# A change to a kernel

A Trainium2 kernel in Tile. Each change is traced through the code before it is run; then its result is given, and at the end why.

## The inputs

From the reference program:

~~~python
kernel_name = 'mk_xattn_seq_d1_seqx_r4_c0a098'
~~~

The reference program's inputs, by name, type and shape:

~~~text
x: float32 [2, 1024, 256]
ctx_768: float32 [2, 154, 192]
L0_xattn_ln1_g: float32 [256]
L0_xattn_ln1_b: float32 [256]
L0_xattn_ln2_g: float32 [256]
L0_xattn_ln2_b: float32 [256]
L0_xattn_ln3_g: float32 [256]
L0_xattn_ln3_b: float32 [256]
L0_xattn_sa_wq: float32 [256, 1024]
L0_xattn_sa_wk: float32 [256, 1024]
L0_xattn_sa_wv: float32 [256, 1024]
L0_xattn_sa_wo: float32 [1024, 256]
L0_xattn_sa_bo: float32 [256]
L0_xattn_ca_wq: float32 [256, 1024]
L0_xattn_ca_wk: float32 [192, 1024]
L0_xattn_ca_wv: float32 [192, 1024]
L0_xattn_ca_wo: float32 [1024, 256]
L0_xattn_ca_bo: float32 [256]
L0_xattn_ff_w1: float32 [256, 2048]
L0_xattn_ff_b1: float32 [2048]
L0_xattn_ff_w2: float32 [1024, 256]
L0_xattn_ff_b2: float32 [256]
~~~

## The kernel

This version passes the check below.

~~~python
from contextlib import ExitStack
import concourse.bass as bass
import concourse.tile as tile
from concourse import mybir
from concourse.masks import make_identity
from concourse._compat import with_exitstack
F32 = mybir.dt.float32
AF = mybir.ActivationFunctionType
ALU = mybir.AluOpType
AX = mybir.AxisListType
P = 128
EPS = 1e-5
@with_exitstack
def tile_transformer_block(ctx: ExitStack, tc: tile.TileContext, a: dict, out: bass.AP):
    nc = tc.nc
    x, cond = a["x"], a["ctx_768"]
    w = {k[len("L0_xattn_"):]: v for k, v in a.items() if k.startswith("L0_xattn_")}
    B, S, D = x.shape
    T, DC = cond.shape[1:]
    DA = w["sa_wq"].shape[1]
    DF = w["ff_w2"].shape[0]
    DH = 64
    NPAIR = DA // (2 * DH)
    HP = NPAIR // 2
    NT = S // P
    GT = 4
    NG = NT // GT
    NC = D // P
    CC = DC // 2
    KP = T // 2
    KB = 32
    NB = -(-T // KB)
    VC = 2 * P
    HB = 512
    QG = 2 * KB
    NM = P // QG
    QH = S // 2
    GH = QH // QG
    NK = HB // KB
    TG = HB // T
    NF = DF // P
    SH = GH // 2
    TF = 2
    LAG = SH // 2
    scale = DH ** -0.5
    const = ctx.enter_context(tc.tile_pool(name="const", bufs=1))
    one = ctx.enter_context(tc.tile_pool(name="one", bufs=1))
    wpool = ctx.enter_context(tc.tile_pool(name="w", bufs=2))
    p2 = ctx.enter_context(tc.tile_pool(name="p2", bufs=2))
    small = ctx.enter_context(tc.tile_pool(name="small", bufs=4))
    pt_ = ctx.enter_context(tc.tile_pool(name="pt", bufs=2))
    pp_ = ctx.enter_context(tc.tile_pool(name="pp", bufs=6))
    ps_s = ctx.enter_context(tc.tile_pool(name="ps_s", bufs=2, space=bass.MemoryType.PSUM))
    ps_m = ctx.enter_context(tc.tile_pool(name="ps_m", bufs=2, space=bass.MemoryType.PSUM))
    ps_o = ctx.enter_context(tc.tile_pool(name="ps_o", bufs=2, space=bass.MemoryType.PSUM))
    def mm_tile(name):
        return ps_m.tile([P, HB], F32, tag="mm", name=name)
    def sum_tile(name):
        return ps_o.tile([P, HB], F32, tag="po", name=name)
    xt = {
        (b, g): const.tile([P, GT, D], F32, tag=f"x{b}{g}", name=f"x{b}{g}")
        for b in range(B) for g in range(NG)
    }
    def load_x(queue, b, t):
        queue.dma_start(
            out=xt[b, t // GT][:, t % GT:t % GT + 2, :],
            in_=x[b, t * P:(t + 2) * P, :].rearrange("(t p) d -> p t d", p=P),
        )
    names = ["ln1_g", "ln1_b", "ln2_g", "ln2_b", "ln3_g", "ln3_b", "ff_b1"]
    n_rows = sum(w[n].shape[0] // P for n in names)
    cols = const.tile([P, n_rows], F32, tag="cols", name="cols")
    row_of, r = {}, 0
    for n in names:
        k = w[n].shape[0] // P
        row_of[n] = r
        if n.startswith("ln1"):
            nc.scalar.dma_start(out=cols[:, r:r + k], in_=w[n].rearrange("(r p) -> p r", p=P))
            n_cols = r + k
        r += k
    rows = pp_.tile([n_rows - n_cols, P], F32, tag="P", name="rows")
    for t in range(0, NT, 2):
        load_x(nc.scalar if t % 4 else nc.sync, 0, t)
    bias = {}
    def load_bias(n):
        bias[n] = one.tile([P, D], F32, tag="bias", name=n)
        nc.sync.dma_start(out=bias[n], in_=w[n].partition_broadcast(P))
    def load_rows(pool, tag, name, src, p, queue=nc.sync):
        c = src.shape[0] // p
        t = pool.tile([p, c, src.shape[1]], F32, tag=tag, name=name)
        queue.dma_start(out=t, in_=src.rearrange("(c p) f -> p c f", p=p))
        return t
    def load_slice(name, c0, n, p):
        return load_rows(wpool, name[3:], f"{name}_{c0}", w[name][:, c0:c0 + n], p)
    wsl, wo = {}, {}
    def load_pair(kind, pr):
        p = P if kind == "sa" else CC
        wsl[kind, pr, "q"] = load_slice(kind + "_wq", pr * P, P, P)
        wsl[kind, pr, "k"] = load_slice(kind + "_wk", pr * P, P, p)
        if kind == "sa":
            wsl[kind, pr, "v"] = load_slice(kind + "_wv", pr * P, P, p)
        elif pr % 2 == 0:
            wsl[kind, pr, "v"] = load_slice(kind + "_wv", pr * P, VC, p)
    def load_out(kind, queue=nc.sync):
        wo[kind] = load_rows(const, "wo", kind + "_wo", w[kind + "_wo"], P, queue)
    load_pair("sa", 0)
    for n in names[2:]:
        k = w[n].shape[0] // P
        nc.sync.dma_start(
            out=rows[row_of[n] - n_cols:row_of[n] - n_cols + k, :],
            in_=w[n].rearrange("(r p) -> r p", p=P),
        )
    cn = []
    for b in range(B):
        cn.append(pp_.tile([KP, 2, DC], F32, tag="P", name=f"cn{b}"))
        nc.sync.dma_start(out=cn[b], in_=cond[b].rearrange("(t p) d -> p t d", p=KP))
    load_bias("sa_bo")
    power = const.tile([P, 2], F32, tag="power", name="power")
    nc.gpsimd.memset(power, -0.5)
    ident = const.tile([P, P], F32, tag="ident", name="ident")
    make_identity(nc, ident)
    ctxT = const.tile([CC, 2, B * T], F32, tag="ctxT", name="ctxT")
    def turn_rows():
        pt = spare["bank"]("p_rows")
        nc.tensor.transpose(
            pt[:, :n_rows - n_cols], rows, ident[:n_rows - n_cols, :n_rows - n_cols]
        )
        return lambda: nc.scalar.copy(cols[:, n_cols:], pt[:, :n_rows - n_cols])
    def turn_context(b):
        pc = spare["bank"](f"pc{b}")
        for c in range(2):
            for i in range(2):
                nc.tensor.transpose(
                    pc[:CC, c * T + i * KP:c * T + (i + 1) * KP],
                    cn[b][:, i, c * CC:(c + 1) * CC], ident[:KP, :KP],
                )
        return lambda: nc.scalar.copy(
            ctxT[:, :, b * T:(b + 1) * T], pc[:CC, :2 * T].rearrange("p (c k) -> p c k", c=2)
        )
    hT, vs, qk, oT = {}, {}, {}, {}
    spare = {"bank": mm_tile, "out": mm_tile}
    added = set()
    def norm_pieces(kind, b, first=False):
        ln = {"sa": "ln1", "ca": "ln2", "ff": "ln3"}[kind]
        g0, b0 = row_of[ln + "_g"], row_of[ln + "_b"]
        st = {}
        def stats(t):
            if t == 0:
                st["hT"] = hT[kind, b] = p2.tile([P, NC, S], F32, tag="hT", name=f"hT_{ln}_{b}")
            if t % 2 == 0:
                st["mv", t] = small.tile([P, 2, 2], F32, tag="mv", name=f"mv_{ln}_{b}_{t}")
            s6 = small.tile([P, 6], F32, tag="st", name=f"st_{ln}_{b}_{t}")
            nc.vector.bn_stats(s6, xt[b, t // GT][:, t % GT, :])
            nc.vector.bn_aggr(st["mv", t // 2 * 2][:, t % 2, :], s6)
        def deviation(t):
            mv = st["mv", t]
            var = small.tile([P, 2], F32, tag="var", name=f"var_{ln}_{b}_{t}")
            (nc.vector if first else nc.gpsimd).tensor_scalar(
                var, mv[:, :, 1], EPS, 1.0, op0=ALU.add, op1=ALU.mult
            )
            rstd = small.tile([P, 2], F32, tag="rstd", name=f"rstd_{ln}_{b}_{t}")
            nc.gpsimd.tensor_tensor(rstd, var, power, ALU.pow)
            st["rstd", t] = rstd
        def normalize(t):
            rstd = st["rstd", t]
            off = small.tile([P, 2], F32, tag="off", name=f"off_{ln}_{b}_{t}")
            nc.vector.scalar_tensor_tensor(
                off, st["mv", t][:, :, 0], -1.0, rstd, op0=ALU.mult, op1=ALU.mult
            )
            pool, tag = (one, "xn") if narrow(kind, b) and not first else (pp_, "P")
            xn = st["xn", t] = pool.tile([P, 2, D], F32, tag=tag, name=f"xn_{ln}_{b}_{t}")
            for i in range(2):
                nc.scalar.activation(
                    xn[:, i, :], xt[b, t // GT][:, t % GT + i, :], AF.Identity,
                    bias=off[:, i:i + 1], scale=rstd[:, i:i + 1],
                )
        def turn(t):
            ph = spare["bank"](f"ph_{ln}_{b}_{t}").rearrange("p (c n) -> p c n", c=NC)
            for i in range(2):
                for c in range(NC):
                    nc.tensor.transpose(
                        ph[:, c, i * P:(i + 1) * P], st["xn", t][:, i, c * P:(c + 1) * P], ident
                    )
            def store():
                for c in range(NC):
                    own = st["hT"][:, c, t * P:(t + 2) * P]
                    gain, shift = cols[:, g0 + c:g0 + c + 1], cols[:, b0 + c:b0 + c + 1]
                    if first:
                        nc.vector.tensor_scalar(
                            own, ph[:, c, :], gain, shift, op0=ALU.mult, op1=ALU.add
                        )
                    else:
                        nc.scalar.activation(
                            own, ph[:, c, :], AF.Identity, bias=shift, scale=gain
                        )
            return store
        return (
            [lambda t=t: stats(t) for t in range(NT)],
            *([lambda t=t, f=f: f(t) for t in range(0, NT, 2)] for f in (deviation, normalize, turn)),
        )
    def narrow(kind, b):
        return kind == "sa" or kind == "ca" and b < B - 1
    def add_biases(kind, b):
        bo = {"sa": "sa_bo", "ca": "ca_bo", "ff": "ff_b2"}[kind]
        def add(t):
            xs = xt[b, t // GT][:, t % GT, :]
            nc.gpsimd.tensor_tensor(xs, xs, bias[bo], ALU.add)
        later.extend(lambda t=t: add(t) for t in range(NT))
        if b == B - 1 and kind != "ff":
            later.append(lambda: load_bias({"sa": "ca_bo", "ca": "ff_b2"}[kind]))
    def norm_beside(kind, b):
        after = {"sa": None, "ca": "sa", "ff": "ca"}[kind]
        stats, deviation, normalize, turn = norm_pieces(kind, b)
        n = 1 if narrow(kind, b) else 2
        lag = {}
        for fns, first in ((turn, 3), (stats, 0), (deviation, 1), (normalize, 2)):
            for i, fn in enumerate(fns):
                t = i if fns is stats else 2 * i + 1
                lag.setdefault(first + t // n, []).append((fn, fns is turn))
        for k in range(NT // n + 3):
            tiles = range(k * n, min((k + 1) * n, NT))
            needs = [(after, b, half, t) for half in range(2) for t in tiles if after]
            def step(fns=lag[k]):
                done = [fn() for fn, _ in fns]
                return next((fn for fn in done if fn), None)
            side.append((any(turns for _, turns in lag[k]), needs, step))
        side.append((False, (), lambda: add_biases(kind, b)))
    def project_half(dst, name, wt, h, n, mul=None):
        pq = mm_tile(f"p{name}_{n}")
        for c in range(NC):
            nc.tensor.matmul(
                pq, lhsT=wt[:, c, :], rhs=h[:, c, n * HB:(n + 1) * HB],
                start=(c == 0), stop=(c == NC - 1),
            )
        if mul is None:
            dk = dst.rearrange("p (h n j) -> p n h j", h=2, j=KB)[:, n * NK // 2:(n + 1) * NK // 2]
            return lambda: nc.scalar.copy(dk, pq.rearrange("p (n h j) -> p n h j", h=2, j=KB))
        return lambda: nc.scalar.activation(dst[:, n * HB:(n + 1) * HB], pq, AF.Copy, scale=mul)
    def project_self_values(v, wt, h, b, pr, n):
        pv = mm_tile(f"pv_sa{b}_{pr}_{n}")
        for i in range(GT):
            for c in range(NC):
                nc.tensor.matmul(
                    pv[:, i * P:(i + 1) * P], lhsT=h[:, c, (n * GT + i) * P:(n * GT + i + 1) * P],
                    rhs=wt[:, c, :],
                    start=(c == 0), stop=(c == NC - 1),
                )
        own = slice(n * GT, (n + 1) * GT)
        def store():
            nc.scalar.copy(v[:, own, 0, :], pv.rearrange("p (t d) -> p t d", d=P))
            nc.sync.dma_start(out=v[:QG, own, 1, :], in_=v[QG:, own, 0, :])
            nc.sync.dma_start(out=v[QG:, own, 1, :], in_=v[:QG, own, 0, :])
        return store
    def self_pieces(b, pr):
        t = {}
        def start():
            t["h"] = hT["sa", b]
            t["q"] = p2.tile([P, S], F32, tag="QT", name=f"q_sa{b}_{pr}")
            t["k"] = p2.tile([P, S], F32, tag="KT", name=f"k_sa{b}_{pr}")
            t["v"] = pt_.tile([P, NT, 2, P], F32, tag="V", name=f"v_sa{b}_{pr}")
            qk["sa", b, pr] = (t["q"], t["k"], t["v"])
        def q(n):
            if n == 0:
                start()
            return project_half(t["q"], f"q_sa{b}_{pr}", wsl["sa", pr, "q"], t["h"], n, scale)
        def k(n):
            return project_half(t["k"], f"k_sa{b}_{pr}", wsl["sa", pr, "k"], t["h"], n)
        def v(n):
            return project_self_values(t["v"], wsl["sa", pr, "v"], t["h"], b, pr, n)
        return [lambda f=f, n=n: f(n) for f in (q, k, v) for n in range(2)]
    def out_piece(kind, b, half, t):
        o = oT[kind, b, half]
        py = spare["out"](f"py_{kind}{b}_{half}_{t}")
        for i in range(HP):
            nc.tensor.matmul(
                py[:, :D], lhsT=o[:, i, t * P:(t + 1) * P], rhs=wo[kind][:, half * HP + i, :],
                start=(i == 0), stop=(i == HP - 1),
            )
        xs = xt[b, t // GT][:, t % GT, :]
        def add():
            nc.vector.tensor_tensor(xs, py[:, :D], xs, ALU.add)
            added.add((kind, b, half, t))
        add.adds = True
        return add
    def scores(u, q, k, g):
        sc = ps_s.tile([P, 2, HB], F32, tag="s", name=f"s_{u}")
        for a4 in range(4):
            a2, h = divmod(a4, 2)
            for j in range(2):
                r = slice(j * DH, (j + 1) * DH)
                c = g * QG + a2 * KB
                nc.tensor.matmul(
                    sc[a4 * KB:(a4 + 1) * KB, j, :], lhsT=q[r, c:c + KB],
                    rhs=k[r, h * HB:(h + 1) * HB], start=True, stop=True,
                    tile_position=(j * DH, a4 * KB),
                )
        return sc
    def exponents(u, sc, st, i):
        pr = pp_.tile([P, 2, HB], F32, tag="P", name=f"p_{u}")
        for j in range(2):
            nc.scalar.activation(
                pr[:, j, :], sc[:, j, :], AF.Exp, bias=st[:, 0, 0, i, j:j + 1],
                accum_out=st[:, 0, 1, i, j:j + 1],
            )
        return pr
    def exchange(st):
        for a4 in range(4):
            o4 = a4 ^ 1
            nc.sync.dma_start(
                out=st[a4 * KB:(a4 + 1) * KB, 1], in_=st[o4 * KB:(o4 + 1) * KB, 0]
            )
    def join(u, st):
        dd = small.tile([P, 2, 4], F32, tag="dd", name=f"dd_{u}")
        neg = st[:, :, 0].rearrange("p s i j -> p s (i j)")
        nc.gpsimd.tensor_tensor(dd[:, 0, :], neg[:, 1, :], neg[:, 0, :], ALU.subtract)
        nc.gpsimd.tensor_tensor(dd[:, 1, :], neg[:, 0, :], neg[:, 1, :], ALU.subtract)
        nc.gpsimd.tensor_scalar(dd, dd, 0.0, 1.0, op0=ALU.min, op1=ALU.mult)
        ee = small.tile([P, 2, 4], F32, tag="ee", name=f"ee_{u}")
        nc.scalar.activation(ee, dd, AF.Exp)
        zz = small.tile([P, 2, 4], F32, tag="zz", name=f"zz_{u}")
        nc.gpsimd.tensor_tensor(zz, ee, st[:, :, 1].rearrange("p s i j -> p s (i j)"), ALU.mult)
        den = small.tile([P, 4], F32, tag="den", name=f"den_{u}")
        nc.gpsimd.tensor_tensor(den, zz[:, 0, :], zz[:, 1, :], ALU.add)
        return ee, den
    def weigh(po, v, pT, t):
        for e in range(2):
            for a2 in range(2):
                r = slice(a2 * QG, (a2 + 1) * QG)
                n = 2 * t + (e ^ a2)
                for j in range(2):
                    nc.tensor.matmul(
                        po[a2][j * DH:(j + 1) * DH, :QH // 2],
                        lhsT=v[r, t, e, j * DH:(j + 1) * DH], rhs=pT[r, j * NK + n, :],
                        start=(t == 0 and e == 0), stop=(t == NT - 1 and e == 1),
                        tile_position=(a2 * QG, j * DH),
                    )
    work, outs = [], []
    side, lates = [], []
    stores, adds = [], []
    later = []
    def run(piece):
        done = piece()
        if done is not None:
            (adds if getattr(done, "adds", False) else stores).append(done)
    def flush(queue):
        for fn in queue:
            fn()
        queue.clear()
    def run_work(n, n_side, bank=None, n_sum=0):
        for _ in range(min(n, len(work))):
            run(work.pop(0))
            n -= 1
        for _ in range(min(n_side, len(side))):
            needs_bank, needs, fn = side[0]
            if needs_bank and not bank and n == 0 or not added.issuperset(needs):
                break
            if needs_bank and not bank:
                n -= 1
            spare["bank"] = bank or mm_tile
            run(fn)
            side.pop(0)
        for i in range(min(n + n_sum, len(outs))):
            spare["out"] = mm_tile if i < n else sum_tile
            run(outs.pop(0))
    def out_pieces(kind, b, half, tiles):
        outs.extend(lambda t=t: out_piece(kind, b, half, t) for t in tiles)
    units = [(b, pr) for b in range(B) for pr in range(NPAIR)]
    NU = len(units)
    SA = 2 * SH * NU
    joins, groups, halves = [], [], {}
    def scale_groups(u, st, members):
        ee, den = join(u, st)
        def reciprocals():
            rd = small.tile([P, 4], F32, tag="rd", name=f"rd_{u}")
            nc.vector.reciprocal(rd, den)
            for i, pr in enumerate(members):
                for j in range(2):
                    c = 2 * i + j
                    nc.gpsimd.tensor_scalar(
                        pr[:, j, :], pr[:, j, :], rd[:, c:c + 1], ee[:, 0, c:c + 1],
                        op0=ALU.mult, op1=ALU.mult,
                    )
                groups.append(pr)
        return reciprocals
    def turn_groups(p):
        h, g = divmod(p, SH)
        if g == 0:
            halves[h] = pt_.tile([P, 2 * NK, QH // 2], F32, tag="pT", name=f"pT_{h}")
        for i in range(2):
            c = (2 * g + i) * KB
            nc.vector.transpose(
                halves[h][:, :, c:c + KB], groups.pop(0).rearrange("p j (n k) -> p (j n) k", k=KB)
            )
    def self_values(h, part):
        b, pr = units[h // 2]
        if part == 0:
            halves[h, "po"] = [sum_tile(f"po_{h}_{a2}") for a2 in range(2)]
            if pr % HP == 0 and h % 2 == 0:
                oT["sa", b, pr // HP] = pt_.tile([P, HP, S], F32, tag="oT", name=f"o_sa{b}_{pr}")
        po = halves[h, "po"]
        for t in range(NT // 2 * part, NT // 2 * (part + 1)):
            weigh(po, qk["sa", b, pr][2], halves[h], t)
        if part == 0:
            return None
        dst = oT["sa", b, pr // HP][:, pr % HP, (h % 2) * QH:(h % 2 + 1) * QH]
        def store():
            for a2 in range(2):
                nc.scalar.copy(
                    dst.rearrange("p (g a i) -> p g a i", a=2, i=KB)[:, :, a2, :],
                    po[a2][:, :QH // 2].rearrange("p (g i) -> p g i", i=KB),
                )
        return store
    def self_first(p):
        b, pr = units[p // (2 * SH)]
        g = p % (2 * SH)
        q, k, _ = qk["sa", b, pr]
        st = small.tile([P, 2, 2, 2, 2], F32, tag="st8", name=f"st_{p}")
        sc = [scores(f"{p}_{i}", q, k, 2 * g + i) for i in range(2)]
        for i in range(2):
            nc.vector.tensor_reduce(st[:, 0, 0, i, :], sc[i], AX.X, ALU.max, negate=True)
        def then():
            members = [exponents(f"{p}_{i}", sc[i], st, i) for i in range(2)]
            late = scale_groups(*joins.pop(0)) if joins else None
            exchange(st)
            joins.append((p, st, members))
            return late
        return then
    held = []
    def self_beside(ui):
        if ui + 2 >= NU:
            load_pair("ca", ui + 2 - NU)
        elif ui > 0:
            load_pair("sa", units[ui + 2][1])
        nxt = self_pieces(*units[ui + 1]) if ui + 1 < NU else cross_pieces(*units[0])
        if ui + 1 < NU:
            work.extend(nxt)
        else:
            work.extend(nxt[:2])
            held.extend(nxt[2:])
        if HP <= ui < NU - 2:
            ob, oh = divmod((ui - HP) // HP, 2)
            t0 = (ui % HP) * 2
            out_pieces("sa", ob, oh, (t0, t0 + 1))
        if ui == 1:
            norm_beside("sa", 1)
        if ui == NPAIR + HP:
            norm_beside("ca", 0)
    def self_drain(p):
        late = scale_groups(*joins.pop(0)) if joins else None
        if p - LAG < SA:
            turn_groups(p - LAG)
        if late:
            late()
        h, hg = divmod(p, SH)
        if hg >= LAG and h - 1 < 2 * NU:
            run(lambda: self_values(h - 1, hg - LAG))
    CG = [(t, min(TG, NT - t)) for t in range(0, NT, TG)]
    CA = len(CG) * NU
    crossed, pTc = {}, {}
    def cross_pieces(b, pr):
        t = {}
        def q(n):
            if n == 0:
                t["q"] = p2.tile([P, S], F32, tag="QT", name=f"q_ca{b}_{pr}")
                t["k"] = p2.tile([P, S], F32, tag="KT", name=f"k_ca{b}_{pr}")
                qk["ca", b, pr] = (t["q"], t["k"])
            return project_half(t["q"], f"q_ca{b}_{pr}", wsl["ca", pr, "q"], hT["ca", b], n, scale)
        def keys():
            pk = mm_tile(f"pk_ca{b}_{pr}")
            for c in range(2):
                nc.tensor.matmul(
                    pk[:, :T], lhsT=wsl["ca", pr, "k"][:, c, :],
                    rhs=ctxT[:, c, b * T:(b + 1) * T], start=(c == 0), stop=(c == 1),
                )
            return lambda: nc.scalar.copy(t["k"][:, :T], pk[:, :T])
        def values():
            v = vs["ca", b, pr // 2] = pt_.tile([P, NM + 1, VC], F32, tag="V", name=f"v_ca{b}_{pr}")
            nc.gpsimd.memset(v[:, NM, :], 0.0)
            pv = mm_tile(f"pv_ca{b}_{pr}")
            m = T - P
            for n, rows_ in ((0, P), (1, m)):
                for c in range(2):
                    nc.tensor.matmul(
                        pv[:rows_, n * VC:(n + 1) * VC],
                        lhsT=ctxT[:, c, b * T + n * P:b * T + n * P + rows_],
                        rhs=wsl["ca", pr, "v"][:, c, :], start=(c == 0), stop=(c == 1),
                    )
            def store():
                for n in range(NM):
                    own = slice(n * QG, (n + 1) * QG)
                    nc.scalar.copy(v[own, n, :], pv[own, :VC])
                nc.scalar.copy(v[:m, NM, :], pv[:m, VC:])
                later.insert(0, lambda: [
                    nc.sync.dma_start(
                        out=v[(1 - n) * QG:(2 - n) * QG, n, :], in_=v[n * QG:(n + 1) * QG, n, :])
                    for n in range(NM)
                ])
                later.insert(1, lambda: [
                    nc.sync.dma_start(out=v[a4 * KB:a4 * KB + m, NM, :], in_=v[:m, NM, :])
                    for a4 in range(1, P // KB)
                ])
            return store
        return [lambda: q(0), lambda: q(1), keys] + ([values] if pr % 2 == 0 else [])
    def cross_first(c):
        ui, n = divmod(c, len(CG))
        b, pr = units[ui]
        t0, nt = CG[n]
        q, k = qk["ca", b, pr]
        k = k[:, :T]
        sc = ps_s.tile([P, 2, HB], F32, tag="s", name=f"sc_{c}")
        for i in range(nt):
            for j in range(2):
                r = slice(j * DH, (j + 1) * DH)
                nc.tensor.matmul(
                    sc[:, j, i * T:(i + 1) * T], lhsT=q[r, (t0 + i) * P:(t0 + i + 1) * P],
                    rhs=k[r, :], start=True, stop=True,
                )
        neg = small.tile([P, 2, TG], F32, tag="neg", name=f"neg_{c}")
        nc.vector.tensor_reduce(
            neg[:, :, :nt], sc[:, :, :nt * T].rearrange("p j (i k) -> p j i k", k=T), AX.X, ALU.max,
            negate=True,
        )
        def then():
            pr_ = pp_.tile([P, 2, TG, NB * KB], F32, tag="P", name=f"p_{c}")
            nc.gpsimd.memset(pr_[:, :, :, T:], 0.0)
            den = small.tile([P, 2, TG], F32, tag="den", name=f"den_{c}")
            for j in range(2):
                for i in range(nt):
                    nc.scalar.activation(
                        pr_[:, j, i, :T], sc[:, j, i * T:(i + 1) * T], AF.Exp,
                        bias=neg[:, j, i:i + 1], accum_out=den[:, j, i:i + 1],
                    )
            def late():
                rden = small.tile([P, 2, TG], F32, tag="rden", name=f"rden_{c}")
                nc.vector.reciprocal(rden[:, :, :nt], den[:, :, :nt])
                for j in range(2):
                    for i in range(nt):
                        nc.gpsimd.tensor_scalar(
                            pr_[:, j, i, :T], pr_[:, j, i, :T], rden[:, j, i:i + 1], 1.0,
                            op0=ALU.mult, op1=ALU.mult,
                        )
                crossed[c] = pr_
            return late
        return then
    def cross_turn(c):
        ui, n = divmod(c, len(CG))
        t0, nt = CG[n]
        pr_ = crossed.pop(c)
        for j in range(2):
            nc.vector.transpose(
                pTc["ring"][:, ui % 3, :, j, t0 * KB:(t0 + nt) * KB].rearrange(
                    "p n (i q) -> p i n q", q=KB),
                pr_[:, j, :nt, :].rearrange("p i (n k) -> p i n k", k=KB),
            )
    def cross_regroup(c):
        for a2 in range(2):
            ui, n = divmod(c - len(CG) - 2 - a2, len(CG))
            if n != 0 or not 0 <= ui < NU:
                continue
            for a4 in range(P // KB):
                half, e = divmod(a4, 2)
                own = slice(a4 * KB, (a4 + 1) * KB)
                src = slice((2 * half + a2) * KB, (2 * half + a2 + 1) * KB)
                blocks = pTc["ring"][src, ui % 3, :2 * NM].rearrange("p (m e) j q -> p m e (j q)", e=2)
                nc.sync.dma_start(
                    out=pTc["pairs"][own, a2].rearrange("p m j q -> p m (j q)"), in_=blocks[:, :, e])
    def cross_values(ui, a2):
        b, pr = units[ui]
        v, v0 = vs["ca", b, pr // 2], pr % 2 * P
        if a2 == 0 and pr % HP == 0:
            oT["ca", b, pr // HP] = pt_.tile([P, HP, S], F32, tag="oT", name=f"o_ca{b}_{pr}")
        quarters = (a2, 2 + a2)
        po = {a4: sum_tile(f"poc_{ui}_{a4}") for a4 in quarters}
        for m in range(NM + 1):
            for a4 in quarters:
                r0, n = (a4 // 2 * QG, QG) if m < NM else (a4 * KB, KB)
                r = slice(r0, r0 + n)
                for j in range(2):
                    nc.tensor.matmul(
                        po[a4][j * DH:(j + 1) * DH, :NT * KB],
                        lhsT=v[r, m, v0 + j * DH:v0 + (j + 1) * DH],
                        rhs=pTc["pairs"][r, a2, m, j] if m < NM else
                        pTc["ring"][r, ui % 3, NB - 1, j, :],
                        start=(m == 0), stop=(m == NM),
                        tile_position=(r0, j * DH),
                    )
        dst = oT["ca", b, pr // HP][:, pr % HP, :].rearrange(
            "p (t a q) -> p t a q", a=P // KB, q=KB)
        def store():
            for a4 in quarters:
                nc.vector.tensor_copy(
                    dst[:, :, a4, :], po[a4][:, :NT * KB].rearrange("p (t q) -> p t q", q=KB)
                )
        return store
    def cross_beside(ui):
        if ui + 2 < NU:
            load_pair("ca", units[ui + 2][1])
        if ui + 1 < NU:
            pieces = cross_pieces(*units[ui + 1])
            work.extend(pieces[:3])
            held.extend(pieces[3:])
        if ui == 3:
            norm_beside("ca", B - 1)
        if ui > HP + 1:
            ob, oh = divmod((ui - HP - 2) // HP, 2)
            t0 = ((ui - HP - 2) % HP) * 2
            out_pieces("ca", ob, oh, (t0, t0 + 1))
        if ui == NPAIR + HP + 1:
            norm_beside("ff", 0)
    def cross_drain(c):
        n = c - 2
        if 0 <= n < CA:
            cross_turn(n)
    def cross_weigh(c):
        for part in range(2):
            ui, n = divmod(c - len(CG) - 4 - part, len(CG))
            if n == 0 and 0 <= ui < NU:
                run(lambda: cross_values(ui, part))
    NBL = NT // TF
    FF = B * NBL * NF
    gated, sums = [], {}
    def hold_gated():
        wf = pt_.tile([P, 2 * NK, QH // 2], F32, tag="pT", name="wf").rearrange("p a b -> p (a b)")
        n1, n2 = NC * 2 * DF, NF * D
        w1 = wf[:, :n1].rearrange("p (c f) -> p c f", c=NC)
        w2 = wf[:, n1:n1 + n2].rearrange("p (f d) -> p f d", f=NF)
        pTc["pairs"] = wf[:, n1 + n2:n1 + n2 + 2 * NM * 2 * NT * KB].rearrange(
            "p (a m j q) -> p a m j q", a=2, m=NM, j=2)
        def part1(c, f):
            nc.sync.dma_start(out=w1[:, c, f:f + HB], in_=w["ff_w1"][c * P:(c + 1) * P, f:f + HB])
        def part2(f):
            nc.sync.dma_start(
                out=w2[:, f:f + 2, :],
                in_=w["ff_w2"][f * P:(f + 2) * P, :].rearrange("(f p) d -> p f d", p=P),
            )
        later.extend(
            lambda c=c, f=f: part1(c, f) for c in range(NC) for f in range(0, 2 * DF, HB))
        later.extend(lambda f=f: part2(f) for f in range(0, NF, 2))
        return w1, w2
    def gate_slot(k):
        blk, f = divmod(k, NF)
        b, t0 = divmod(blk * TF, NT)
        b1 = row_of["ff_b1"]
        h = hT["ff", b]
        if f == 0:
            sums[blk, "u"] = pt_.tile([P, NF, TF * P], F32, tag="V", name=f"u{blk}")
        pa = ps_s.tile([P, 2, HB], F32, tag="s", name=f"pa{k}")
        for half in (1, 0):
            for c in range(NC):
                nc.tensor.matmul(
                    pa[:, half, :TF * P],
                    lhsT=w1[:, c, half * DF + f * P:half * DF + (f + 1) * P],
                    rhs=h[:, c, t0 * P:(t0 + TF) * P], start=(c == 0), stop=(c == NC - 1),
                )
        gate = pp_.tile([P, TF * P], F32, tag="P", name=f"gate{k}")
        nc.scalar.activation(
            gate, pa[:, 1, :TF * P], AF.Gelu, bias=cols[:, b1 + NF + f:b1 + NF + f + 1]
        )
        nc.vector.scalar_tensor_tensor(
            sums[blk, "u"][:, f, :], pa[:, 0, :TF * P], cols[:, b1 + f:b1 + f + 1], gate,
            op0=ALU.add, op1=ALU.mult,
        )
        gated.append(k)
    def sum_slot():
        k = gated.pop(0)
        blk, f = divmod(k, NF)
        b, t0 = divmod(blk * TF, NT)
        if f == 0:
            sums[blk] = [sum_tile(f"pf{blk}_{i}") for i in range(TF)]
        for i in range(TF):
            nc.tensor.matmul(
                sums[blk][i][:, :D], lhsT=sums[blk, "u"][:, f, i * P:(i + 1) * P], rhs=w2[:, f, :],
                start=(f == 0), stop=(f == NF - 1),
            )
        if f < NF - 1:
            return None
        def store():
            for i in range(TF):
                t = t0 + i
                xs = xt[b, t // GT][:, t % GT, :]
                nc.vector.tensor_tensor(xs, sums[blk][i][:, :D], xs, ALU.add)
            t = t0 % GT
            nc.sync.dma_start(
                out=out[b, t0 * P:(t0 + TF) * P, :].rearrange("(t p) d -> p t d", p=P),
                in_=xt[b, t0 // GT][:, t:t + TF, :],
            )
        return store
    with tc.manual_schedule():
        stats, deviation, normalize, turn = norm_pieces("sa", 0, True)
        q0, q1, k0, k1, *values = self_pieces(*units[0])
        spare["bank"] = sum_tile
        def emit(*pieces):
            for piece in pieces:
                run(piece)
            flush(stores)
        warm = sum_tile("warm")
        for _ in range(26):
            nc.tensor.transpose(warm[:, :P], ident, ident)
        emit(stats[0], stats[1], deviation[0], stats[2], stats[3], deviation[1])
        emit(normalize[0], stats[4], stats[5], deviation[2])
        emit(normalize[1], turn[0])
        emit(normalize[2], turn[1])
        emit(stats[6], stats[7], deviation[3], q0, normalize[3], k0)
        emit(turn[2])
        emit(turn[3])
        emit(k1)
        later.append(lambda: load_pair("sa", units[1][1]))
        later.append(lambda: load_pair("sa", units[2][1]))
        later.extend(lambda t=t: load_x(nc.scalar, B - 1, t) for t in range(0, NT, 2))
        later.append(lambda: load_out("sa", nc.scalar))
        side.append((True, (), turn_rows))
        side.extend((True, (), lambda b=b: turn_context(b)) for b in range(B))
        work.extend([q1] + values)
        add_biases("sa", 0)
        for p in range(SA):
            if p % (2 * SH) == 0:
                self_beside(p // (2 * SH))
            if p == SA - SH:
                work.extend(held)
                held.clear()
            then = self_first(p)
            flush(stores)
            late = then()
            if p >= LAG:
                turn_groups(p - LAG)
            flush(adds)
            if late:
                late()
            if later:
                later.pop(0)()
            h, hg = divmod(p, SH)
            if h == 0 or hg < LAG:
                full = hg % 2 == 0 or outs and p < SA - 2 * SH
                run_work(2 if full and p < SA - 2 * SH else 1, 1, sum_tile)
            else:
                run(lambda: self_values(h - 1, hg - LAG))
        for c in range(CA):
            if c == 0:
                pTc["ring"] = pt_.tile(
                    [P, 2 * NK, QH // 2], F32, tag="pT", name="pT_ca"
                ).rearrange("p a b -> p (a b)")[:, :3 * 2 * NB * NT * KB].rearrange(
                    "p (u n j q) -> p u n j q", u=3, n=NB, j=2)
            if c == 0:
                out_pieces("sa", B - 1, 0, range(NT // 2, NT))
            if c == SH + 1:
                out_pieces("sa", B - 1, 1, range(NT))
                outs.append(lambda: load_out("ca"))
            if c == SH:
                w1, w2 = hold_gated()
            if c % len(CG) == 0:
                cross_beside(c // len(CG))
            if c % len(CG) == len(CG) - 1:
                work.extend(held)
                held.clear()
            flush(adds)
            then = cross_first(c)
            flush(stores)
            flush(lates)
            lates.append(then())
            if c <= SH:
                self_drain(SA + c)
            cross_regroup(c)
            cross_drain(c)
            cross_weigh(c)
            flush(stores)
            run_work(2, 1, n_sum=2 * (SH < c < 2 * NPAIR and c % len(CG) == 0))
            for _ in range(min(2, len(later))):
                later.pop(0)()
        for k in range(FF):
            c = CA + k
            flush(adds)
            gate_slot(k)
            flush(stores)
            flush(lates)
            if k == 3 * len(CG):
                norm_beside("ff", B - 1)
            cross_regroup(c)
            cross_drain(c)
            cross_weigh(c)
            flush(stores)
            if k == 0:
                out_pieces("ca", B - 1, 0, range(NT - 2 * TF, NT))
            if k == len(CG) + 2:
                out_pieces("ca", B - 1, 1, range(NT))
            if k > len(CG) + 2:
                for _ in range(min(2, len(gated) - 1)):
                    run(sum_slot)
                flush(stores)
            run_work(2, 1)
            if later:
                later.pop(0)()
        while gated:
            run(sum_slot)
            flush(stores)
_INS = [
    "x", "ctx_768",
    "L0_xattn_ln1_g", "L0_xattn_ln1_b", "L0_xattn_ln2_g", "L0_xattn_ln2_b",
    "L0_xattn_ln3_g", "L0_xattn_ln3_b",
    "L0_xattn_sa_wq", "L0_xattn_sa_wk", "L0_xattn_sa_wv", "L0_xattn_sa_wo", "L0_xattn_sa_bo",
    "L0_xattn_ca_wq", "L0_xattn_ca_wk", "L0_xattn_ca_wv", "L0_xattn_ca_wo", "L0_xattn_ca_bo",
    "L0_xattn_ff_w1", "L0_xattn_ff_b1", "L0_xattn_ff_w2", "L0_xattn_ff_b2",
]
def kernel(**inputs):
    import numpy as _np
    import concourse.bacc as _bacc
    from concourse.bass_utils import run_bass_kernel_spmd as _run
    nc = _bacc.Bacc("TRN2", target_bir_lowering=False, num_devices=1)
    arrays, args = {}, {}
    for name in _INS:
        v = _np.ascontiguousarray(inputs[name])
        arrays[f"in_{name}_dram"] = v
        args[name] = nc.dram_tensor(
            f"in_{name}_dram", v.shape, mybir.dt.from_np(v.dtype), kind="ExternalInput"
        ).ap()
    shape = arrays["in_x_dram"].shape
    out = nc.dram_tensor("out_0_dram", shape, F32, kind="ExternalOutput").ap()
    with tile.TileContext(nc) as tc:
        tile_transformer_block(tc, args, out)
    r = _run(nc, [arrays], core_ids=[0])
    return r.results[0]["out_0_dram"]
~~~

## The check

Each version is built for the chip and then run in the instruction-level simulator with its race detector on. The run must end, and the outputs must be finite and agree with the reference within bounds. A version can fail by a data race, a semaphore race, a deadlock, NaN or inf, wrong values, a read of memory that it has not written, or a refusal by the build. The simulator fills memory that was never written with NaN and refuses most reads of bytes that still belong to an earlier tile. Tile gives a tile its slot at its first write; tiles of one tag take their slots in the order in which the code first writes them, while other ready work may be reordered; a deadlock over slots is found when the kernel is built.

## Change 1, to the kernel above

~~~diff
--- before.py
+++ after.py
@@ -74,12 +74,16 @@
         k = w[n].shape[0] // P
         row_of[n] = r
         if n.startswith("ln1"):
-            nc.scalar.dma_start(out=cols[:, r:r + k], in_=w[n].rearrange("(r p) -> p r", p=P))
             n_cols = r + k
         r += k
     rows = pp_.tile([n_rows - n_cols, P], F32, tag="P", name="rows")
     for t in range(0, NT, 2):
         load_x(nc.scalar if t % 4 else nc.sync, 0, t)
+    for n in names[:2]:
+        k = w[n].shape[0] // P
+        nc.scalar.dma_start(
+            out=cols[:, row_of[n]:row_of[n] + k], in_=w[n].rearrange("(r p) -> p r", p=P)
+        )
     bias = {}
     def load_bias(n):
         bias[n] = one.tile([P, D], F32, tag="bias", name=n)
@@ -184,7 +188,7 @@
                 for c in range(NC):
                     own = st["hT"][:, c, t * P:(t + 2) * P]
                     gain, shift = cols[:, g0 + c:g0 + c + 1], cols[:, b0 + c:b0 + c + 1]
-                    if first:
+                    if first and (c == 0 or t % 4 == 0):
                         nc.vector.tensor_scalar(
                             own, ph[:, c, :], gain, shift, op0=ALU.mult, op1=ALU.add
                         )
@@ -224,13 +228,16 @@
                 return next((fn for fn in done if fn), None)
             side.append((any(turns for _, turns in lag[k]), needs, step))
         side.append((False, (), lambda: add_biases(kind, b)))
-    def project_half(dst, name, wt, h, n, mul=None):
+    def project_half(dst, name, wt, h, n, mul=None, parts=1):
         pq = mm_tile(f"p{name}_{n}")
-        for c in range(NC):
-            nc.tensor.matmul(
-                pq, lhsT=wt[:, c, :], rhs=h[:, c, n * HB:(n + 1) * HB],
-                start=(c == 0), stop=(c == NC - 1),
-            )
+        for i in range(parts):
+            own = slice(i * HB // parts, (i + 1) * HB // parts)
+            for c in range(NC):
+                nc.tensor.matmul(
+                    pq[:, own], lhsT=wt[:, c, :],
+                    rhs=h[:, c, n * HB + own.start:n * HB + own.stop],
+                    start=(c == 0), stop=(c == NC - 1),
+                )
         if mul is None:
             dk = dst.rearrange("p (h n j) -> p n h j", h=2, j=KB)[:, n * NK // 2:(n + 1) * NK // 2]
             return lambda: nc.scalar.copy(dk, pq.rearrange("p (n h j) -> p n h j", h=2, j=KB))
@@ -263,7 +270,9 @@
                 start()
             return project_half(t["q"], f"q_sa{b}_{pr}", wsl["sa", pr, "q"], t["h"], n, scale)
         def k(n):
-            return project_half(t["k"], f"k_sa{b}_{pr}", wsl["sa", pr, "k"], t["h"], n)
+            parts = 2 if (b, pr, n) == (0, 0, 1) else 1
+            return project_half(
+                t["k"], f"k_sa{b}_{pr}", wsl["sa", pr, "k"], t["h"], n, parts=parts)
         def v(n):
             return project_self_values(t["v"], wsl["sa", pr, "v"], t["h"], b, pr, n)
         return [lambda f=f, n=n: f(n) for f in (q, k, v) for n in range(2)]
@@ -692,16 +701,29 @@
             for piece in pieces:
                 run(piece)
             flush(stores)
-        warm = sum_tile("warm")
-        for _ in range(26):
-            nc.tensor.transpose(warm[:, :P], ident, ident)
-        emit(stats[0], stats[1], deviation[0], stats[2], stats[3], deviation[1])
-        emit(normalize[0], stats[4], stats[5], deviation[2])
-        emit(normalize[1], turn[0])
-        emit(normalize[2], turn[1])
-        emit(stats[6], stats[7], deviation[3], q0, normalize[3], k0)
-        emit(turn[2])
-        emit(turn[3])
+        warm = mm_tile("warm")
+        def busy(n):
+            for _ in range(n):
+                nc.tensor.transpose(warm[:, :P], ident, ident)
+        busy(32)
+        emit(stats[0], stats[1], deviation[0])
+        emit(stats[2], normalize[0], stats[3], deviation[1])
+        copies = turn[0]()
+        busy(10)
+        emit(stats[4], normalize[1])
+        copies()
+        emit(stats[5], deviation[2])
+        copies = turn[1]()
+        busy(4)
+        copies()
+        emit(normalize[2], stats[6], stats[7], deviation[3])
+        q_copy, copies = q0(), turn[2]()
+        emit(normalize[3])
+        q_copy()
+        copies()
+        k_copy, copies = k0(), turn[3]()
+        k_copy()
+        copies()
         emit(k1)
         later.append(lambda: load_pair("sa", units[1][1]))
         later.append(lambda: load_pair("sa", units[2][1]))
~~~

### Trace

1. The diff, hunk by hunk.
 - Hunk 1: the two `nc.scalar.dma_start` loads of `cols` for `ln1_g` and `ln1_b` move behind the `load_x` loop. It touches `cols`, `row_of`, `n_cols` and the ACT DMA queue.
 - Hunk 2: in the `first` path, `store` gives some copies out of `ph` to ScalarE. It touches the `po` PSUM tile `ph` and `hT`.
 - Hunk 3: `project_half` gains `parts`. It touches an `mm` bank.
 - Hunk 4: `k(n)` uses `parts=2` for (0, 0, 1).
 - Hunk 5: the prologue is reordered, `warm` moves from tag `po` to tag `mm`, and the pieces are called directly with their copies held back. It touches tags `mm`, `po`, `P` and the small tags.

2. Shapes. `ph` is a 512-column bank split `"p (c n)"` with c=NC and written at columns 0 to 255 of each c. With `own` covering two P columns this gives NC at most 2, so D is at most 256. Both c lie in one bank. `stats` has NT entries and the prologue uses indices 0..7, so NT=8 and S=1024. The other lists hold t=0,2,4,6.

3. Hunk 1: is `n_cols` or `row_of` lost? `row_of[n] = r` and `n_cols = r + k` both stay in the loop. After `ln1_b`, `n_cols` is the sum of both row counts. The new loop takes `names[:2]`, exactly `ln1_g` and `ln1_b`, and writes `cols[:, row_of[n]:row_of[n] + k]`, the same bytes as before. The reassigned `k` and `n` are set again by each later loop before use. The first reader is the first `copies()` of `turn[0]`, much later in the program, so Tile's read-after-write wait stands on the DMA. The `rows` tile is allocated with `n_rows - n_cols`, known by then. Closed.

4. Hunk 2 by hand. t=0: `t % 4 == 0`, both c on VectorE. t=2: c=0 VectorE, c=1 ScalarE. t=4: both VectorE. t=6: split again. Operands of the new ScalarE form: input `ph[:, c, :]` in PSUM fp32, output `hT` in SBUF, bias and scale as [P,1] columns of `cols`. ScalarE may read PSUM and take pointer operands. Identity of `scale*in + bias` with `bias=shift, scale=gain` equals gain times value plus shift. Values agree.

5. Question: at t=2 VectorE reads c=0 and ScalarE reads c=1 of one bank, all quadrants. Can they collide? The Trainium skill's PSUM page says that even two reads by different engines on one bank and quadrant raise the collision error. Both views come from a single tile `ph_ln1_0_2`, and Tile's bank tracker serializes any same-bank pair of two engines within a tensor, reads against reads included. The ScalarE read therefore waits for the VectorE read. `tc.manual_schedule()` fixes the order, and nothing printed here turns off Tile's dependencies. The writes go to separate c rows of `hT`, so nothing overlaps there. Closed by the tracker, at the cost of some overlap.

6. Hunks 3 and 4. For parts=1, `own` is 0:512 and the rhs is `n*512` to `n*512+512`, as before. For parts=2: i=0 gives 0:256 with rhs 512:768, i=1 gives 256:512 with rhs 768:1024. The output [128,256] and rhs widths match. Does the second `start=(c == 0)` spoil the first half? It clears the written bits of the whole bank on the four quadrants, not the data. The c loop is the inner one, so the i=0 group has done its last matmul before i=1 starts, and no later accumulation lands on 0:256. The Trainium skill's PSUM page says that only bits are cleared and old data stays readable. The copy reads all 512 columns, every one written. The keyword call `project_half(..., n, parts=parts)` leaves `mul=None`, so the copy path is the `dk` one, as for keys before. Closed.

7. Hunk 5, data order.
 - `stats[0]`, `stats[1]`, `deviation[0]`; then `normalize[0]` reads `st["rstd", 0]`: present.
 - `stats[2]`, `stats[3]`, `deviation[1]`; then `turn[0]()` reads `st["xn", 0]`: present.
 - `normalize[1]` comes after `deviation[1]`; `stats[5]` and `deviation[2]` come after `stats[4]`.
 - `turn[1]()` uses xn of t=2: present.
 - `normalize[2]`, then `stats[6]`, `stats[7]`, `deviation[3]`.
 - `turn[2]()` uses xn of t=4; `normalize[3]` follows, then `turn[3]()`.
 No dictionary key is read before it is set. Each direct call returns a closure, because `turn` returns `store` and `project_half` returns a lambda. `stores` is empty during these calls, so the `flush(stores)` in `emit` runs nothing out of turn.

8. Are the columns of `hT` ready? `q0` and `k0` read 0:512, stored by the copies of `turn[0]` (0:256) and `turn[1]` (256:512). Both `copies()` calls precede `q0()`. The copies of `turn[2]` and `turn[3]` (512:1024) precede `emit(k1)`. `q1` and the values come later still. The name `copies` is overwritten only after each use: turn 0 called, turn 1 called, turn 2 called before `k_copy, copies = ...`. `q0` calls `start()`, which makes `t["k"]` before `k0`. Closed.

9. Tag `mm`, two slots. `warm` takes A at `busy(32)`. `q0`'s `pq` takes B. `k0`'s `pq` needs A, and the last access to `warm` is `busy(4)`, before `q0`. `k1` needs B, released by `q_copy()`, earlier than `emit(k1)`. Is `warm` written after its slot moves on? `busy` is never called after `q0`. No cycle.

10. Tag `po`, two slots. `ph` of t=0 takes A, t=2 takes B, t=4 needs A after the first `copies()`, t=6 needs B after the second. Each release precedes its taker in program order. The `busy(10)` transposes write `warm` in another bank while `ph` waits for its copy, so that data is untouched. Closed.

11. Tag `P`, six slots: `rows`, `cn0`, `cn1`, xn0, xn1, xn2 fill them (B=2 as the code names the batches). xn3 needs a seventh. `rows` and the contexts stay live until `turn_rows` and `turn_context`, so the free slot must be xn0's, read last by `turn[0]`. `turn[0]`, `turn[1]` and `turn[2]` all precede `normalize[3]`, so the slot is free. First-write order in the tag is unchanged. The four-slot small tags: four `mv`, `var`, `rstd` and `off`; the eight `st` tiles die at their `bn_aggr`. Closed.

12. Queue cycles: every wait found points to an instruction earlier in program order, including ScalarE's c=1 copy at t=2 (waits for VectorE c=0 and PE) and `q_copy` behind the activations of `normalize[3]` (waits for xn0's slot, freed by PE work already issued). The split of copies across engines adds no backward wait. `warm` is never read, and `ident` is written by `make_identity` before `busy(32)`.

13. Weighing: no step leaves a fault. The riskiest new access is ScalarE reading `ph[:, 1, :]` beside VectorE reading `ph[:, 0, :]` in one bank; it closes because both are views of the one tile made by `spare["bank"](f"ph_{ln}_{b}_{t}")`, whose same-bank accesses Tile orders. Next is the slot of `warm`, closed by `busy(4)` standing before `q0()`. The forecast is a pass.

Verdict before the run: it passes the check (chance of passing: 93 in 100).

### Result

The version passed the check. It also gave the right result on a Trainium2 chip.

## Why change 1 passed

A near version read memory that it had not written, or went out of bounds:

~~~text
RuntimeError: Attempt to read data for sbuf tensor hT_ln1_0_157 (id: 21) accessed memory that's uninitialized
~~~

From that version to this one:

~~~diff
--- before.py
+++ after.py
@@ -711,10 +711,19 @@
         copies = turn[0]()
         busy(10)
-        emit(stats[4], normalize[1], lambda: copies)
+        emit(stats[4], normalize[1])
+        copies()
         emit(stats[5], deviation[2])
         copies = turn[1]()
         busy(4)
-        emit(lambda: copies, normalize[2])
-        emit(stats[6], stats[7], deviation[3], q0, turn[2], k0, normalize[3], turn[3], k1)
+        copies()
+        emit(normalize[2], stats[6], stats[7], deviation[3])
+        q_copy, copies = q0(), turn[2]()
+        emit(normalize[3])
+        q_copy()
+        copies()
+        k_copy, copies = k0(), turn[3]()
+        k_copy()
+        copies()
+        emit(k1)
         later.append(lambda: load_pair("sa", units[1][1]))
         later.append(lambda: load_pair("sa", units[2][1]))
~~~

The easiest break is the key projection `k1`. It reads `h[:, c, n * HB + own.start:n * HB + own.stop]` with n=1, which is columns 512 to 1023 of `hT`. Only the `store` closures of `turn[2]` (512 to 767) and `turn[3]` (768 to 1023) write those columns. Tile orders a read only behind a write that the code has already issued, so both closures must be called before `k1`. Here `copies()` follows `q_copy()`, a second `copies()` follows `k_copy()`, and only then comes `emit(k1)`.

In the near version one call held `q0, turn[2], k0, normalize[3], turn[3], k1`. `emit` first runs every piece, and `run` only appends the returned closures to `stores`. `flush(stores)` comes after the last piece. The matmuls of `k1` were therefore issued before either write of the upper half of `hT`, and the simulator reported a read of uninitialized bytes of `hT_ln1_0_157`. The message names the tile but not the reader. `k1` is very likely the reader, since `q0` and `k0` read columns 0 to 511, whose closures were flushed by earlier `emit` calls. The deciding rule is in the code: a held-back copy is no writer until it is called. The message confirms it.

The shared bank of `ph` closes on Tile's same-bank ordering, and the `parts=2` groups close because each finishes before the next `start`.

The trace in hindsight. The forecast was right. Step 8 decided it: it set the columns of `hT` against the calls, with both upper-half `copies()` standing before `emit(k1)`, and that is the very order the near version lacked. Step 7 adds that `stores` is empty during the direct calls. The clean run and the correct chip result agree with step 5 on the bank shared by VectorE and ScalarE and with step 6 on the second `start`. Step 9 has the slots right: `warm` and `k0` on one, `q0` and `k1` on the other. Steps 5 and 12 rest partly on Tile's documented same-bank tracking rather than on printed lines.

To carry over. When a change defers PSUM-to-SBUF copies as closures or regroups pieces into one `emit`, find where each closure is really called and check that every column range a later matmul reads has its copy issued before that matmul.
